# Lower-half state sums divided between two accumulators, the second begun on ScalarE at state 3, with the gt ring cut to three slots and its start-up aliases moved

A Trainium2 kernel in raw Bass, reviewed for correctness before it was run.

## The reference

~~~python
import numpy as np
import jax
import jax.numpy as jnp
def _softmax(x, axis=-1):
    return jax.nn.softmax(x, axis=axis)
def _gelu(x):
    return jax.nn.gelu(x, approximate=True)
def _silu(x):
    return jax.nn.silu(x)
def _sigmoid(x):
    return jax.nn.sigmoid(x)
def _layernorm(x, axis=-1, eps=1e-05):
    m = jnp.mean(x, axis=axis, keepdims=True)
    v = jnp.var(x, axis=axis, keepdims=True)
    return (x - m) / jnp.sqrt(v + eps)
def _scatter_add(tgt, idx, src, axis=0):
    return tgt.at[idx].add(src)
def _segment_sum(src, seg, n):
    return jax.ops.segment_sum(src, seg, n)
kernel_name = 'mk_seq_postln_d1_jaxref_r4_5884d6'
def setup_inputs(seed: int=0):
    np.random.seed(seed)
    _w = jnp.asarray
    def _L0_attn_setup():
        import jax, jax.numpy as jnp
        import numpy as np
        D_MODEL = 256
        N_STATE = 16
        D_INNER = 2 * D_MODEL
        DT_RANK = (D_MODEL + 15) // 16
        K_CONV = 4
        B, L = (1, 256)
        def _causal_dw_conv(x, w, b):
            K = w.shape[1]
            xp = jnp.pad(x, ((0, 0), (K - 1, 0), (0, 0)))
            Lx = x.shape[1]
            out = b
            for k in range(K):
                out = out + xp[:, k:k + Lx, :] * w[:, k]
            return out
        def _selective_scan(u, delta, A, Bm, Cm, D):
            dA = jnp.exp(delta[..., None] * A)
            dBu = delta[..., None] * Bm[:, :, None, :] * u[..., None]
            dA_t = jnp.moveaxis(dA, 1, 0)
            dBu_t = jnp.moveaxis(dBu, 1, 0)
            C_t = jnp.moveaxis(Cm, 1, 0)
            def step(h, inp):
                dA_i, dBu_i, C_i = inp
                h = dA_i * h + dBu_i
                y = jnp.einsum('bdn,bn->bd', h, C_i)
                return (h, y)
            h0 = jnp.zeros(u.shape[:1] + A.shape, dtype=u.dtype)
            _, ys = jax.lax.scan(step, h0, (dA_t, dBu_t, C_t))
            y = jnp.moveaxis(ys, 0, 1)
            return y + u * D
        key = jax.random.key(seed)
        ks = jax.random.split(key, 9)
        s = lambda fan_in: 1.0 / np.sqrt(fan_in)
        x = jax.random.normal(ks[0], (B, L, D_MODEL), dtype=jnp.float32)
        W_in = jax.random.normal(ks[1], (D_MODEL, 2 * D_INNER), dtype=jnp.float32) * s(D_MODEL)
        conv_w = jax.random.normal(ks[2], (D_INNER, K_CONV), dtype=jnp.float32) * s(K_CONV)
        conv_b = jnp.zeros((D_INNER,), dtype=jnp.float32)
        W_x = jax.random.normal(ks[3], (D_INNER, DT_RANK + 2 * N_STATE), dtype=jnp.float32) * s(D_INNER)
        W_dt = jax.random.normal(ks[4], (DT_RANK, D_INNER), dtype=jnp.float32) * s(DT_RANK)
        b_dt = jax.random.normal(ks[5], (D_INNER,), dtype=jnp.float32) * 0.01
        A_log = jnp.log(jnp.broadcast_to(jnp.arange(1, N_STATE + 1, dtype=jnp.float32), (D_INNER, N_STATE)))
        D = jnp.ones((D_INNER,), dtype=jnp.float32)
        W_out = jax.random.normal(ks[6], (D_INNER, D_MODEL), dtype=jnp.float32) * s(D_INNER)
        return {'x': x, 'W_in': W_in, 'conv_w': conv_w, 'conv_b': conv_b, 'W_x': W_x, 'W_dt': W_dt, 'b_dt': b_dt, 'A_log': A_log, 'D': D, 'W_out': W_out}
    _L0_attn_in = _L0_attn_setup()
    def _L0_ffn_setup():
        import jax, jax.numpy as jnp
        import numpy as np
        DIM = 256
        HIDDEN = 768
        SCALE = 1.0 / 127.0
        def _dequant(w_int, dtype):
            return w_int.astype(dtype) * jnp.asarray(SCALE, dtype)
        key = jax.random.key(seed)
        k_x, k_g, k_u, k_d = jax.random.split(key, 4)
        x = jax.random.normal(k_x, (4, 512, DIM), dtype=jnp.float32)
        w_gate = jax.random.randint(k_g, (HIDDEN, DIM), -127, 128, dtype=jnp.int32)
        w_up = jax.random.randint(k_u, (HIDDEN, DIM), -127, 128, dtype=jnp.int32)
        w_down = jax.random.randint(k_d, (DIM, HIDDEN), -127, 128, dtype=jnp.int32)
        return {'x': x, 'w_gate': w_gate, 'w_up': w_up, 'w_down': w_down}
    _L0_ffn_in = _L0_ffn_setup()
    _d = {'L0_attn_x': _L0_attn_in['x'], 'L0_attn_W_in': _L0_attn_in['W_in'], 'L0_attn_conv_w': _L0_attn_in['conv_w'], 'L0_attn_conv_b': _L0_attn_in['conv_b'], 'L0_attn_W_x': _L0_attn_in['W_x'], 'L0_attn_W_dt': _L0_attn_in['W_dt'], 'L0_attn_b_dt': _L0_attn_in['b_dt'], 'L0_attn_A_log': _L0_attn_in['A_log'], 'L0_attn_D': _L0_attn_in['D'], 'L0_attn_W_out': _L0_attn_in['W_out'], 'L0_ffn_w_gate': _L0_ffn_in['w_gate'], 'L0_ffn_w_up': _L0_ffn_in['w_up'], 'L0_ffn_w_down': _L0_ffn_in['w_down']}
    _x0 = _d['L0_attn_x']
    _d['L0_attn_x'] = jax.random.normal(jax.random.fold_in(jax.random.key(seed), 1), (4, 2048, 256), dtype=_x0.dtype)
    del _x0
    return _d
def reference(L0_attn_x, L0_attn_W_in, L0_attn_conv_w, L0_attn_conv_b, L0_attn_W_x, L0_attn_W_dt, L0_attn_b_dt, L0_attn_A_log, L0_attn_D, L0_attn_W_out, L0_ffn_w_gate, L0_ffn_w_up, L0_ffn_w_down):
    def _L0_attn_ref(x, W_in, conv_w, conv_b, W_x, W_dt, b_dt, A_log, D, W_out):
        import jax, jax.numpy as jnp
        import numpy as np
        D_MODEL = 256
        N_STATE = 16
        D_INNER = 2 * D_MODEL
        DT_RANK = (D_MODEL + 15) // 16
        K_CONV = 4
        B, L = (1, 256)
        def _causal_dw_conv(x, w, b):
            K = w.shape[1]
            xp = jnp.pad(x, ((0, 0), (K - 1, 0), (0, 0)))
            Lx = x.shape[1]
            out = b
            for k in range(K):
                out = out + xp[:, k:k + Lx, :] * w[:, k]
            return out
        def _selective_scan(u, delta, A, Bm, Cm, D):
            dA = jnp.exp(delta[..., None] * A)
            dBu = delta[..., None] * Bm[:, :, None, :] * u[..., None]
            dA_t = jnp.moveaxis(dA, 1, 0)
            dBu_t = jnp.moveaxis(dBu, 1, 0)
            C_t = jnp.moveaxis(Cm, 1, 0)
            def step(h, inp):
                dA_i, dBu_i, C_i = inp
                h = dA_i * h + dBu_i
                y = jnp.einsum('bdn,bn->bd', h, C_i)
                return (h, y)
            h0 = jnp.zeros(u.shape[:1] + A.shape, dtype=u.dtype)
            _, ys = jax.lax.scan(step, h0, (dA_t, dBu_t, C_t))
            y = jnp.moveaxis(ys, 0, 1)
            return y + u * D
        silu = jax.nn.silu
        x_and_res = x @ W_in
        x_in, res = jnp.split(x_and_res, 2, axis=-1)
        x_conv = silu(_causal_dw_conv(x_in, conv_w, conv_b))
        x_dbl = x_conv @ W_x
        dt, Bm, Cm = jnp.split(x_dbl, [DT_RANK, DT_RANK + N_STATE], axis=-1)
        delta = jax.nn.softplus(dt @ W_dt + b_dt)
        A = -jnp.exp(A_log)
        y = _selective_scan(x_conv, delta, A, Bm, Cm, D)
        return y * silu(res) @ W_out
    def _L0_ffn_ref(x, w_gate, w_up, w_down):
        import jax, jax.numpy as jnp
        import numpy as np
        DIM = 256
        HIDDEN = 768
        SCALE = 1.0 / 127.0
        def _dequant(w_int, dtype):
            return w_int.astype(dtype) * jnp.asarray(SCALE, dtype)
        wg = _dequant(w_gate, x.dtype)
        wu = _dequant(w_up, x.dtype)
        wd = _dequant(w_down, x.dtype)
        gate = jnp.einsum('bsd,hd->bsh', x, wg)
        up = jnp.einsum('bsd,hd->bsh', x, wu)
        h = jax.nn.silu(gate) * up
        return jnp.einsum('bsh,dh->bsd', h, wd)
    x = L0_attn_x
    x = _layernorm(x + _L0_attn_ref(x, L0_attn_W_in, L0_attn_conv_w, L0_attn_conv_b, L0_attn_W_x, L0_attn_W_dt, L0_attn_b_dt, L0_attn_A_log, L0_attn_D, L0_attn_W_out), axis=-1)
    x = _layernorm(x + _L0_ffn_ref(x, L0_ffn_w_gate, L0_ffn_w_up, L0_ffn_w_down), axis=-1)
    return x
_drawn_inputs = setup_inputs
def setup_inputs(seed=0):
    import zlib
    import numpy as np
    out = dict(_drawn_inputs(seed))
    spreads = {'L0_attn_conv_b': (0.0, 0.1), 'L0_attn_D': (1.0, 0.2)}
    factors = {'L0_attn_b_dt': 8.0}
    for name, (base, spread) in spreads.items():
        noise = np.random.default_rng([zlib.crc32(name.encode()), seed]).standard_normal(out[name].shape)
        drawn = base * np.exp(spread * noise) if base else spread * noise
        out[name] = jnp.asarray(drawn.astype(out[name].dtype))
    for name, factor in factors.items():
        out[name] = (out[name] * factor).astype(out[name].dtype)
    return out
~~~

## The kernel before

This version passed the check below.

Parts that the change does not touch are left out, as marked.

~~~python
from contextlib import ExitStack
import numpy as np
import concourse.bass as bass
from concourse import mybir
F32 = mybir.dt.float32
F32R = mybir.dt.float32r
F16 = mybir.dt.float16
I32 = mybir.dt.int32
ALU = mybir.AluOpType
ACT = mybir.ActivationFunctionType
P = 128
T = 512
TT = T // P
KCONV = 4
HALO = KCONV - 1
LN_EPS = 1e-5
W_SCALE = 1.0 / 127.0
EXP_SET = "natural_log_exp_and_others"
SILU_SET = "silu_and_others"
FILL_AT = {"xin0": (0, 0), "xin1": (1, 2), "xin2": (2, 2), "yt0": (6,), "xin3": (7, 7), "yt1": (8,),
           "o0": (9, 9, 11, 11), "conv0": (12,), "o1": (14, 14, 14, 14), "o2": (15, 15, 17, 17), "conv1": (16,),
           "o3": (19, 19, 19, 19), "conv2": (20,), "res0": (22, 22), "res1": (22, 23), "conv3": (25,),
           "res2": (26, 27), "res3": (27, 29), "x1t0": (28,), "x1t1": (31,), "gate0": (36, 37), "gate1": (37, 37),
           "gate2": (39, 39), "gate3": (39, 39), "gate4": (40, 41), "gate5": (42, 43), "dtb": (43, 44, 45, 45),
           "up0": (45, 46), "up1": (47, 47), "ct": (47,), "dt0": (47,), "up2": (49, 49), "up3": (49, 49),
           "dt1": (50,), "up4": (51, 51), "up5": (51, 51), "dt2": (52,), "down0": (53, 54, 54, 54, 54, 55),
           "down1": (55, 55, 56, 56, 58, 58), "dt3": (58,), "down2": (58, 59, 59, 59, 60, 60),
           "down3": (60, 62, 62, 62, 62, 63)}
FILLS = list(FILL_AT)
FRONT = ("xin", "conv", "res", "dtb", "ct", "dt")
F_FILLS = [name for name in FILLS if name.rstrip("0123456789") in FRONT]
K_FILLS = [name for name in FILLS if name not in F_FILLS]
NF, NK = len(F_FILLS), len(K_FILLS)
F_AT = {name: n for n, name in enumerate(F_FILLS)}
K_AT = {name: n for n, name in enumerate(K_FILLS)}
FILL_BANKS = 2
UPPER = LOWER = 2
TURN_AT, WEIGH_AT, ADD_AT, BACK_AT = (4, 4, 6, 7), (5, 7), (5, 7), (7, 9)
GT = 4
READ_AT = {"conv0": 14, "conv1": 20, "conv2": 22, "conv3": 26, "ct": 48, "down0": 55, "down1": 57, "down2": 63,
           "down3": 63, "dt0": 49, "dt1": 51, "dt2": 55, "dt3": 59, "dtb": 46, "gate0": 38, "gate1": 39, "gate2": 40,
           "gate3": 42, "gate4": 42, "gate5": 44, "o0": 12, "o1": 15, "o2": 18, "o3": 20, "res0": 24, "res1": 25,
           "res2": 28, "res3": 31, "up0": 47, "up1": 47, "up2": 49, "up3": 49, "up4": 51, "up5": 51, "x1t0": 30,
           "x1t1": 33, "xin0": 2, "xin1": 4, "xin2": 4, "xin3": 9, "yt0": 8, "yt1": 10}
BEAT = {"times u": [53, 55, 58, 63], "x1 low": [33, 34], "mean": [22, 65], "rstd": [23, 65], "shift": [26, 86],
        "norm": [29, 86], "silu uz": 35, "silu gate": 45, "y upper": [6, 6], "times z": [11, 12, 12, 15]}
FIRST_FILLS = ["xin0", "xin1", "xin2", "xin3", "conv2", "conv0", "conv1", "conv3", "dtb", "dt0", "dt1", "ct", "dt2", "dt3"]
FIRST_RES = ["gate0", "gate1", "gate2", "gate3"]
FIRST_CONVS = [2, 0, 1, 3]
DIAGONAL = FIRST_CONVS[0]
WARM = 20
CAST_AT, WEIGHT_PARTS = 13, 9
FIRST_AT = {name: n for n, name in enumerate(FIRST_FILLS)}
FIRST_BANKS = FILL_BANKS + 4
assert sorted(FIRST_FILLS + ["res0", "res1", "res2", "res3"]) == sorted(F_FILLS)
STORE_AT = max(BEAT["norm"][1] + 1 - 64, 0)
AHEAD = 2
SILUS = sorted(BEAT[name] for name in ("silu uz", "silu gate"))
SAVE_AT = 3
assert all(b - a > AHEAD + 1 for a, b in zip(SILUS, SILUS[1:]))
assert not [n for n, at in READ_AT.items() if n[:2] == "dt" and n != "dtb" and at - 1 in SILUS]
assert not [b for b in BEAT["rstd"] if b - 1 in SILUS or b - 65 in SILUS]
def due(names, beat):
    return [name for name in names if READ_AT[name] == beat]
def state_due(at, i, beat):
# ... lines 66 to 68 left out
    return (i, n) if n >= 0 else (i - 1, n + 16)
def in_steps(at, beat, first, last):
    return not (first if beat < at else last)
def tiles_due(kind, beat):
    return [n for n, at in enumerate(BEAT[kind]) if at == beat]
def mamba_swiglu(nc, x, x_t, w_in, conv_w, conv_b, w_x, w_dt, b_dt, a_log, d_skip, w_out, w_gate_t, w_up_t,
                 w_down_t, out):
    rows, DM = x.shape
    DI = w_out.shape[0]
    NS = a_log.shape[1]
    R = w_dt.shape[0]
    HID = w_down_t.shape[0]
    SEQ = 2048
    NCH = rows // T
    PER_SEQ = SEQ // T
    KK, DB, HB = DM // P, DI // P, HID // P
    NH = NS * DB
    NUP, NLOW = NS * UPPER, NS * LOWER
    NSUM = (NS - 1) * LOWER
    HALF = UPPER * P
    DP = DB // 2
    PIECE = 2
    NB = NS // PIECE
    assert conv_w.shape == (P, DI // (P // KCONV))
    assert PER_SEQ == 4
    assert DB == TT == UPPER + LOWER == 4 and KK == 2 and HB == 6 and NS == 16 and R == 16
    XB, XC = 32, 64
    XD = P
    GROUP = P // KCONV
    GROUPS = P // GROUP
    DBU = 4
# ... lines 100 to 102 left out
    b_rows = nc.dram_tensor("b_rows", [NS, T], F32, kind="Internal").ap()
    with ExitStack() as ctx:
        def sb(name, shape, dt=F32):
            return ctx.enter_context(nc.sbuf_tensor(name, shape, dt))
        def bank(name):
            return ctx.enter_context(nc.psum_tensor(name, [P, T], F32))
        def sem(name):
            return ctx.enter_context(nc.semaphore(name))
        win_s = sb("win_s", [P, KK, 2 * DI])
        wx_s = sb("wx_s", [P, DB, XD])
        ones_row = sb("ones_row", [XD, 1])
# ... lines 114 to 118 left out
        convb_s = sb("convb_s", [P, DB])
        a_s = sb("a_s", [P, DB, NS])
        d_s = sb("d_s", [P, DB])
        diag_d = sb("diag_d", [P, DB, P])
# ... lines 123 to 128 left out
        u = sb("u", [P, 2, DB, T])
        z = sb("z", [P, 2, DB, T])
        delta = sb("delta", [P, 2, DB, T])
        du = sb("du", [P, 2, DB, T])
        xd = sb("xd", [XD, T])
        ct = sb("ct", [P, 2, TT, NS])
        brep = sb("brep", [P, 2, PIECE, T])
        dbu = sb("dbu", [P, DBU, T])
        da_ahead = sb("da_ahead", [P, AHEAD, T])
        h = sb("h", [P, 2, DB, T + 1])
        carry = sb("carry", [P, NS, DB])
        acc = sb("acc", [P, 2, LOWER, DI])
        gt = sb("gt", [P, GT, DI])
        eye = gt[:, 0, 0:GROUP]
        convw_s = gt[:, 1, 0:DB * GROUPS].rearrange("p (m g) -> p m g", m=DB)
        direct_w = gt[:, 3, 0:KCONV]
        direct_d = gt[:, 2, :].rearrange("p (k d) -> p k d", k=KCONV)
        kb = sb("kb", [P, HB, T])
        xr = sb("xr", [P, 2, TT, DM])
        x1t = sb("x1t", [P, 2, KK, T], F32R)
        stats = sb("stats", [P, 6, TT])
        row_sum = stats[:, 0:2, :]
        neg_mean, sq, rstd, nmr = [stats[:, n, :] for n in range(2, 6)]
        da = [bank(f"da{n}") for n in range(2)]
        ht_upper, ht_lower = bank("ht_upper"), bank("ht_lower")
        y_upper = [bank(f"y_upper{n}") for n in range(2)]
        fill_banks = [bank(f"fill{n}") for n in range(FILL_BANKS)]
        win_loaded, res_loaded = sem("win_loaded"), sem("res_loaded")
# ... lines 157 to 161 left out
        da_ready, dbu_ready, h_ready = sem("da_ready"), sem("dbu_ready"), sem("h_ready")
        upper_turned, lower_turned = sem("upper_turned"), sem("lower_turned")
        gt_ready, gt_back, upper_done = sem("gt_ready"), sem("gt_back"), sem("upper_done")
        acc_begun, acc_done = sem("acc_begun"), sem("acc_done")
        carry_saved, zeros_set = sem("carry_saved"), sem("zeros_set")
        first_loaded = [sem(f"first_loaded{m}") for m in range(DB)]
# ... lines 168 to 191 left out
        def row_of_b(n):
            return acc[:, 0, n, 0:P]
        def high16(k):
            return kb[:, HB - KK + k, :].bitcast(F16)[:, 0:T]
        squares = kb[:, HB - 1, :].bitcast(mybir.dt.bfloat16).rearrange("p (t d) -> p t d", t=TT)
        def xt_place(c):
            return kb[:, 0:KK, :] if isinstance(c, int) and c == 1 else xt_s[:, :, :]
        def tap_rows(c, m, rows):
            if isinstance(c, int) and c == 0 and m:
                return h[rows, m // 2, :, 0:T]
            return xs[rows, :, :]
        def after(eng, semaphore, value):
            if not isinstance(value, int) or value > 0:
                eng.wait_ge(semaphore, value)
        def fill_bank(name):
            return fill_banks[FILLS.index(name) % FILL_BANKS]
        def front_bank(c, name):
            if isinstance(c, int) and c == 0:
                return (y_upper + fill_banks + [ht_upper, ht_lower])[FIRST_AT[name] % FIRST_BANKS]
            return fill_bank(name)
        def front_filled(c, name):
            if isinstance(c, int) and c == 0:
                return FIRST_AT[name] + 1
            return c * NF + (F_AT[name] + 1)
        def ahead(beat):
            for start in SILUS:
                if start < beat <= start + AHEAD:
                    return beat - start - 1
            return None
        def times_u(eng, unit, c, par, m):
# ... lines 222 to 228 left out
            unit.tensor_tensor(du[:, par, m, :], d, u[:, par, m, :], ALU.mult).then_inc(du_ready, 1)
        spare = da + fill_banks + [ht_upper, ht_lower] + y_upper
        DA0, DA1, FILL0, FILL1, HT0, HT1, TURN, YF = range(8)
        TAIL = {"y2": DA0, "y3": DA1, "o0": FILL1, "o1": HT0, "o2": HT1, "x0": YF, "o3": TURN,
# ... lines 233 to 235 left out
        LAST, LPAR = NCH - 1, (NCH - 1) % 2
        HALFT = T // 2
        NPAIR = HB // 2
        def tail_bank(name):
            return spare[TAIL[name]]
        def wait_tail(eng, name):
            eng.wait_ge(tail_filled, list(TAIL).index(name) + 1)
        def tile(t):
            return slice(t * P, (t + 1) * P)
        def half_of(t):
# ... lines 246 to 252 left out
        def _(sp):
# ... lines 254 to 270 left out
            def write_b(c):
                for half in range(2):
                    after(sp, b_loaded[half], 8 * NB * c)
                after(sp, xd_ready, 2 * c + 2)
                sp.dma_start(b_rows, xd[XB:XB + NS, :]).then_inc(b_written, 16)
            def spread_b(c, p, later=0):
                if p == 0:
# ... lines 278 to 286 left out
            w_in_v = w_in.rearrange("(k p) n -> p k n", p=P)
            sp.dma_start(win_s[:, :, 0:DI], w_in_v[:, :, 0:DI]).then_inc(win_loaded, 16)
            sp.dma_start(convw_s[:, :, :], conv_w.rearrange("p (m g) -> p m g", m=DB)).then_inc(conv_loaded, 16)
            sp.dma_start(convb_s[:, :], conv_b).then_inc(conv_loaded, 16)
            sp.dma_start(win_s[:, :, DI:2 * DI], w_in_v[:, :, DI:2 * DI]).then_inc(res_loaded, 16)
            w_x_v = w_x.rearrange("(m p) n -> p m n", p=P)
            sp.dma_start(wx_s[:, :, 0:R], w_x_v[:, :, 0:R]).then_inc(small_loaded, 16)
            sp.dma_start(wx_s[:, :, XB:XB + NS], w_x_v[:, :, R:R + NS]).then_inc(small_loaded, 16)
            sp.dma_start(wx_s[:, :, XC:XC + NS], w_x_v[:, :, R + NS:R + 2 * NS]).then_inc(small_loaded, 16)
            sp.wait_ge(wdt_zero, 1)
            sp.dma_start(wdt_s[0:R, :], w_dt).then_inc(small_loaded, 16)
# ... lines 298 to 305 left out
            for tile, w in ((integers(0), w_gate_t), (integers(1), w_up_t), (wd_s[:, :, :], w_down_t)):
                sp.dma_start(tile.bitcast(I32), w.rearrange("(k p) n -> p k n", p=P)).then_inc(w_loaded, 16)
            write_b(0)
            sp.wait_ge(b_written, 16)
# ... lines 310 to 312 left out
            SP_ORDER = [kind for _, kind in sorted(
# ... lines 314 to 351 left out
        def _(pe):
# ... lines 353 to 369 left out
            def wait_bank(i, name):
                if isinstance(i, int) and i == -1:
                    if FIRST_AT[name] >= FIRST_BANKS:
                        held = FIRST_FILLS[FIRST_AT[name] - FIRST_BANKS]
                        s, _, count = taken[held]
                        pe.wait_ge(s, FIRST_CONVS.index(int(held[-1])) + 1 if held[:4] == "conv" else count)
                    return
                n, back_by, seen = FILLS.index(name), 0, False
# ... lines 378 to 406 left out
            def conv(c, name, m):
                if isinstance(c, int) and c == 0:
                    pe.wait_ge(first_loaded[m], 16 * KCONV)
                else:
                    if m + 1 < DB:
                        pe.wait_ge(xin_ready, c * (DB + 1) + (m + 3))
                    pe.wait_ge(xs_loaded, 16 * KCONV * DB * (c - 1) + 16 * KCONV * (m + 1))
                wait_bank(c - 1, name)
                for g in range(GROUPS):
# ... lines 416 to 418 left out
            def direct_conv():
                wait_bank(-1, f"conv{DIAGONAL}")
                pe.wait_ge(direct_ready, KCONV)
                pe.wait_ge(xin_ready, DIAGONAL + 2)
                for k in range(KCONV):
# ... lines 424 to 438 left out
            def turn_c(c):
                pe.wait_ge(xd_ready, 2 * c + 2)
                wait_bank(c - 1, "ct")
                for t in range(TT):
                    mm = nc.tensor.transpose(front_bank(c, "ct")[:, t * NS:(t + 1) * NS],
                                             xd[XC:XC + NS, t * P:(t + 1) * P], ident[XC:XC + NS, XC:XC + NS])
                mm.then_inc(fp_ready, 1)
            def dt_proj(c, name, m):
                pe.wait_ge(xd_ready, 2 * c + 2)
                wait_bank(c - 1, name)
                more = len(FIRST_RES) if isinstance(c, int) and c == 0 and name == FIRST_FILLS[-1] else 0
                nc.tensor.matmul(front_bank(c, name)[:, :], wdt_s[:, m * P:(m + 1) * P], xd[:, :],
                                 start=True, stop=True).then_inc(fp_ready, 1 + more)
            def turn_sum(c, name, par, pair):
                wait_bank(c + 1, name)
                for k in range(2):
                    skip(fill_bank(name), par, 2 * pair + k, slice(HALF, T), k == 0)
                pe.wait_ge(acc_done, (c + 1) * NSUM)
                for k in range(2):
                    for t in range(LOWER):
                        m = 2 * pair + k
                        mm = turn_onto(fill_bank(name)[:, k * HALF + t * P:k * HALF + (t + 1) * P],
                                       acc[:, par, t, m * P:(m + 1) * P], k == 1 and t == LOWER - 1)
                mm.then_inc(kp_ready, 1)
            def turn_onto(dst, block, last):
                return nc.tensor.matmul(dst, lhsT=block, rhs=ident[:, :], is_transpose=True, start=False, stop=last,
                                        skip_group_check=True)
            def skip(bank, par, m, times, begins):
                nc.tensor.matmul(bank[:, m % 2 * HALF:(m % 2 + 1) * HALF], diag_d[:, m, :], u[:, par, m, times],
                                 start=begins, stop=False, skip_group_check=True)
            def out_proj(c, name, t, m):
                pe.wait_ge(upper_done if t < UPPER else lower_done, c * DP + m // 2 + 1)
                if m == 0:
                    wait_bank(c + 1, name)
                mm = nc.tensor.matmul(fill_bank(name)[:, 0:DM], kb[:, m, t * P:(t + 1) * P], wout_s[:, m, :],
                                      start=(m == 0), stop=(m == DB - 1))
                if m == DB - 1:
                    mm.then_inc(kp_ready, 1)
            def turn_x1(c, name, par, k):
                wait_bank(c + 1, name)
                for t in range(TT):
                    pe.wait_ge(x1_ready, c * TT + t + 1)
                    mm = nc.tensor.transpose(fill_bank(name)[:, t * P:(t + 1) * P],
                                             xr[:, par, t, k * P:(k + 1) * P], ident[:, :])
                mm.then_inc(kp_ready, 1)
# ... lines 484 to 515 left out
            def fill(i, par, beat, front, back):
                for name, beats in FILL_AT.items():
# ... lines 518 to 524 left out
                    for part, at in enumerate(beats):
# ... lines 526 to 533 left out
                        elif kind == "dtb":
                            dt_b(i + 1, par, part)
                        elif kind == "ct":
                            turn_c(i + 1)
                        elif kind == "dt":
# ... lines 539 to 549 left out
                        else:
                            down(i - 1, name, n, part)
            def turn(bank, n, t):
                for m in range(DB):
                    mm = nc.tensor.transpose(bank[:, m * P:(m + 1) * P], h[:, n % 2, m, t * P:(t + 1) * P], ident[:, :])
                return mm
            def turn_upper(i, n, k):
                pe.wait_ge(h_ready, i * NH + (n + 1) * DB)
                after(pe, gt_ready, i * NUP + n * UPPER + k)
                turn(ht_upper, n, k).then_inc(upper_turned, 1)
            def turn_lower(i, n, k):
                pe.wait_ge(h_ready, i * NH + (n + 1) * DB)
                before = n * LOWER + k - 1
                if 0 <= before < LOWER:
                    pe.wait_ge(acc_begun, i * LOWER + before + 1)
                else:
                    after(pe, acc_done, i * NSUM + max(before - LOWER + 1, 0))
                turn(ht_lower, n, UPPER + k).then_inc(lower_turned, 1)
            def turn_back(i, par, n, k):
                if n == 0 and k == 0:
                    after(pe, upper_copied, i * DP)
                pe.wait_ge(gt_ready, i * NUP + n * UPPER + k + 1)
                for m in range(DB):
                    mm = nc.tensor.matmul(y_upper[m // 2][:, (m % 2) * HALF + k * P:(m % 2) * HALF + (k + 1) * P],
                                          lhsT=gt[:, (n * UPPER + k) % GT, m * P:(m + 1) * P], rhs=ident[:, :],
                                          is_transpose=True, start=(n == 0 and k == 0 and m % 2 == 0),
                                          stop=(n == NS - 1 and k == UPPER - 1 and m % 2 == 1),
                                          skip_group_check=True)
                mm.then_inc(gt_back, 1)
                if k == 0 and 0 < n <= DB:
                    skip(y_upper[(n - 1) // 2], par, n - 1, slice(0, HALF), False)
            def turns(i, par, beat, first, last):
                for j, at in enumerate(TURN_AT + BACK_AT):
                    due_now = state_due(at, i, beat)
                    if due_now is None or not in_steps(at, beat, first, last):
                        continue
                    c, n = due_now
# ... lines 587 to 627 left out
            def step(i, par):
                first, last = [isinstance(i, int) and i == c for c in (0, NCH - 1)]
                if isinstance(i, int) and i == 1:
                    pe.wait_ge(w_loaded, 16 * 4)
                    pe.wait_ge(w_ready, WEIGHT_PARTS)
                for beat in range(NH):
                    turns(i, par, beat, first, False)
                    fill(i, 1 - par, beat, not last, not first)
                    if not (isinstance(i, int) and i + 2 >= NCH):
                        fill_ahead(i, beat)
            steps(step)
            def tail_skip(name, k):
                for m in range(DB):
                    nc.tensor.matmul(tail_bank(name)[:, tile(m)], diag_d[:, m, :], u[:, LPAR, m, tile(UPPER + k)],
                                     start=(m == 0), stop=False, skip_group_check=True)
            for beat in range(NH):
                if state_due(BACK_AT[1], NCH, beat) == (LAST, NS - 1):
                    pe.wait_ge(h_ready, NCH * NH)
                    for k in range(LOWER):
                        tail_skip(f"y{UPPER + k}", k)
                turns(NCH, NCH % 2, beat, False, True)
            def tail_turn_y(name, k):
                pe.wait_ge(acc_done, NCH * NSUM - (LOWER - 1 - k))
                for m in range(DB):
                    mm = turn_onto(tail_bank(name)[:, tile(m)], acc[:, LPAR, k, tile(m)], m == DB - 1)
                mm.then_inc(tail_filled, 1)
            def tail_out(name, t):
                pe.wait_ge(y_tile, t + 1)
                for m in range(DB):
                    mm = nc.tensor.matmul(tail_bank(name)[:, 0:DM], kb[:, m, tile(t)], wout_s[:, m, :],
                                          start=(m == 0), stop=(m == DB - 1))
                mm.then_inc(tail_filled, 1)
            def tail_turn_x1(name, half):
                pe.wait_ge(x1_ready, LAST * TT + 2 * half + 2)
                for k in range(KK):
                    for t in range(2):
                        mm = nc.tensor.transpose(tail_bank(name)[:, tile(2 * k + t)],
                                                 xr[:, LPAR, 2 * half + t, tile(k)], ident[:, :])
                mm.then_inc(tail_filled, 1)
            def tail_hidden(name, w, half, pair):
                pe.wait_ge(high_ready, LAST * KK + half + 1)
                pe.wait_ge(low_ready, LAST * KK + half + 1)
                for j in range(2):
                    for k in range(KK):
                        for part in range(2):
                            mm = nc.tensor.matmul(tail_bank(name)[:, half_of(j)], w[:, k, tile(2 * pair + j)],
                                                  x1t[:, part, k, half_of(half)], start=(k == 0 and part == 0),
                                                  stop=(k == KK - 1 and part == 1))
# ... lines 676 to 684 left out
            for name in TAIL:
# ... lines 686 to 689 left out
                elif kind == "o":
                    if n == 1:
                        pe.wait_ge(gt_ready, NCH * NUP)
                    elif n == 2:
                        pe.wait_ge(acc_done, NCH * NSUM)
                    tail_out(name, n)
                elif kind == "x":
# ... lines 697 to 710 left out
        def _(act):
# ... lines 712 to 719 left out
            def read_front(c, par, names):
                for name in names:
# ... lines 722 to 743 left out
                    else:
# ... lines 745 to 749 left out
                        act.wait_ge(softplus_step, done + 1)
                        nc.scalar.activation(d, d, ACT.Exp, scale=-1.0).then_inc(softplus_step, 1)
                        act.wait_ge(softplus_step, done + 2)
                        nc.scalar.activation(d, d, ACT.Ln, bias=1.0).then_inc(softplus_step, 1)
# ... lines 754 to 771 left out
            def reciprocal_std(c, par, which):
# ... lines 773 to 783 left out
                act.wait_ge(rstd_step, 2 * (2 * c + which) + 1)
                nc.scalar.activation(rstd[:, :], rstd[:, :], ACT.Exp, scale=-0.5).then_inc(rstd_step, 1)
            def copy_y(pair, times, y):
                return copy(kb[:, 2 * pair:2 * pair + 2, times], y.rearrange("p (m t) -> p m t", m=2))
            def back(c, par, beat):
                for pair in tiles_due("y upper", beat):
                    act.wait_ge(res2_done, TT * (c + 1))
                    act.wait_ge(gt_back, (c + 1) * NUP)
                    copy_y(pair, slice(0, HALF), y_upper[pair]).then_inc(upper_copied, 1)
                for name in due(K_FILLS, beat):
                    n = int(name[-1])
                    b = fill_bank(name)
                    if name[:2] == "yt":
                        act.wait_ge(kp_ready, c * NK + K_AT[name] + 1)
                        copy_y(n, slice(HALF, T), b).then_inc(lower_copied, 1)
                    elif name[:3] == "x1t":
                        act.wait_ge(kp_ready, c * NK + K_AT[name] + 1)
# ... lines 801 to 808 left out
            def tail_std(which, t):
# ... lines 810 to 820 left out
                act.wait_ge(rstd_step, 2 * (2 * LAST + k) + 1)
                nc.scalar.activation(rstd[:, t:t + 1], rstd[:, t:t + 1], ACT.Exp, scale=-0.5).then_inc(rstd_step, 1)
            def tail_cut(half):
                wait_tail(act, f"x{half}")
                copy(tail_high(half), tail_bank(f"x{half}").rearrange("p (k t) -> p k t", k=KK)).then_inc(high_cut, 1)
                act.wait_ge(high_cut, LAST * KK + half + 1)
                copy(x1t[:, 0, :, half_of(half)], tail_high(half)).then_inc(high_ready, 1)
# ... lines 828 to 838 left out
            def exp(i, par, beat):
# ... lines 840 to 843 left out
                if slot is None:
                    dst, used = da[beat % 2], beat - 2
                    while ahead(used) is not None:
                        used -= 2
                else:
                    dst = da_ahead[:, slot, :]
                    window = SILUS.index(beat - slot - 1)
                    used = (SILUS[window - 1] - (0 if window else NH)) + 1 + slot
                after(act, h_ready, i * NH + used + 1)
                nc.scalar.activation(dst[:, :], delta[:, par, m, :], ACT.Exp, scale=a_s[:, m, n:n + 1])\
                    .then_inc(da_ready, 1)
            def weigh(i, par, n, k):
                if n == 0:
                    act.wait_ge(ct_ready, i + 1)
                act.wait_ge(upper_turned, i * NUP + n * UPPER + k + 1)
                after(act, gt_back, i * NUP + n * UPPER + k + 1 - GT)
                nc.scalar.activation(gt[:, (n * UPPER + k) % GT, :], ht_upper[:, :], ACT.Copy, scale=ct[:, par, k, n:n + 1])\
                    .then_inc(gt_ready, 1)
            def begin_sum(i, par, k):
                act.wait_ge(ct_ready, i + 1)
                act.wait_ge(lower_turned, i * NLOW + k + 1)
                nc.scalar.activation(acc[:, par, k, :], ht_lower[:, :], ACT.Copy, scale=ct[:, par, UPPER + k, 0:1])\
                    .then_inc(acc_begun, 1)
            def sums(i, par, beat, first, last):
                for k in range(2):
                    due_now = state_due(WEIGH_AT[k], i, beat)
                    if due_now is not None and in_steps(WEIGH_AT[k], beat, first, last):
                        c, n = due_now
                        weigh(c, par if beat >= WEIGH_AT[k] else 1 - par, n, k)
                    if beat == ADD_AT[k] and not last:
                        begin_sum(i, par, k)
            for g in range(GROUPS):
                act.dma_start(direct_w[slice(g, P, GROUPS), :],
                              conv_w.rearrange("(j k) n -> n j k", k=KCONV)[DIAGONAL * GROUPS + g],
                              allow_slow_non_contiguous=True).then_inc(direct_loaded, 16)
            nc.scalar.preload_act_table_set(SILU_SET)
            act.wait_ge(conv_loaded, 32)
            act.wait_ge(tiles_set, 5)
            copy(xin[:, :, 0:HALO], xin[:, :, T:T + HALO]).then_inc(xin_ready, 1)
            read_front(0, 0, ["xin0"])
            for m in FIRST_CONVS[1:]:
                act.wait_ge(xin_ready, m + 2)
                for k in range(1, KCONV, 2):
                    act.dma_start(tap_rows(0, m, slice(k, P, KCONV)), xin[:, m, k:k + T]).then_inc(first_loaded[m], 16)
            for m in FIRST_CONVS:
                act.wait_ge(fp_ready, front_filled(0, f"conv{m}"))
# ... lines 890 to 893 left out
            nc.scalar.activation(a_s[:, :, :], a_s[:, :, :], ACT.Exp).then_inc(a_exp, 1)
            read_front(0, 0, ["dtb", "dt0", "dt1", "ct"])
            act.wait_ge(a_ready, 1)
            act.wait_ge(b_loaded[0], 16)
# ... lines 898 to 901 left out
            def step(i, par):
                first, last = [isinstance(i, int) and i == c for c in (0, NCH - 1)]
                for beat in range(NH):
# ... lines 905 to 913 left out
                    if first:
                        for m, name in enumerate(FIRST_RES):
                            if READ_AT[name] == beat:
                                act.wait_ge(first_res_ready, m + 1)
                                copy(z[:, 0, m, :], fill_bank(name)[:, :]).then_inc(first_res_raw, 1)
                    if beat in SILUS:
                        for b in range(beat + 1, beat + 1 + AHEAD):
# ... lines 921 to 954 left out
        def _(pool):
# ... lines 956 to 993 left out
            def times_z(c, par, k):
                if k < DP:
                    pool.wait_ge(z_ready, max(c + 1, 2))
                    pool.wait_ge(upper_copied, c * DP + k + 1)
                else:
# ... lines 999 to 1039 left out
        def _(dve):
# ... lines 1041 to 1080 left out
            def tail_residual(which, t):
# ... lines 1082 to 1085 left out
                elif t == 0:
                    dve.wait_ge(xr_loaded[LPAR], 8 * (LAST - LPAR) + 16)
                    dve.wait_ge(nmr_ready, 2 * LAST)
                wait_tail(dve, name)
# ... lines 1090 to 1096 left out
            def tail_norm(which, t):
                dve.wait_ge(mean_ready, 2 * LAST + which * TT + t + 1)
                dve.wait_ge(rstd_step, 2 * (2 * LAST + which * TT + t + 1))
                nc.vector.tensor_scalar(xr[:, LPAR, t, :], xr[:, LPAR, t, :], neg_mean[:, t:t + 1], rstd[:, t:t + 1],
                                        ALU.add, ALU.mult).then_inc((x1_ready, o_ready)[which], 1)
            def tail_low(half):
                dve.wait_ge(high_cut, LAST * KK + half + 1)
                nc.vector.tensor_tensor(x1t[:, 1, :, half_of(half)],
                                        tail_bank(f"x{half}").rearrange("p (k t) -> p k t", k=KK), tail_high(half),
                                        ALU.subtract).then_inc(low_ready, 1)
            def tail_hid(half, pair):
# ... lines 1108 to 1110 left out
                wait_tail(dve, name)
                nc.vector.scalar_tensor_tensor(out=hid, in0=tail_bank(name).rearrange("p (n t) -> p n t", n=2),
                                               scalar=W_SCALE, in1=hid, op0=ALU.mult, op1=ALU.mult)\
                    .then_inc(hid_ready, 1)
            def scan(i, beat):
                n, m = beat // DB, beat % DB
                slot = ahead(beat)
                dve.wait_ge(da_ready, i * NH + beat + 1)
                dve.wait_ge(dbu_ready, i * NH + beat + 1)
                after(dve, lower_turned, i * NLOW + (n - 1) * LOWER)
                after(dve, carry_saved, i * NS + n - 1)
                nc.vector.tensor_tensor_scan(h[:, n % 2, m, 0:T], da[beat % 2][:, :] if slot is None
                                             else da_ahead[:, slot, :], dbu[:, beat % DBU, :],
                                             carry[:, n, m:m + 1], ALU.mult, ALU.add).then_inc(h_ready, 1)
            def sum_states(i, par, n, k):
                if n == 0:
                    return
                dve.wait_ge(lower_turned, i * NLOW + n * LOWER + k + 1)
                if n == 1:
                    dve.wait_ge(acc_begun, i * LOWER + k + 1)
                else:
                    dve.wait_ge(acc_done, i * NSUM + (n - 2) * LOWER + k + 1)
                nc.vector.scalar_tensor_tensor(out=acc[:, par, k, :], in0=ht_lower[:, :],
                                               scalar=ct[:, par, UPPER + k, n:n + 1], in1=acc[:, par, k, :],
                                               op0=ALU.mult, op1=ALU.add).then_inc(acc_done, 1)
            def sums(i, par, beat, first, last):
                for k in range(2):
                    due_now = state_due(ADD_AT[k], i, beat)
                    if due_now is not None and in_steps(ADD_AT[k], beat, first, last):
                        c, n = due_now
                        sum_states(c, par if beat >= ADD_AT[k] else 1 - par, n, k)
            nc.vector.memset(wdt_s[:, :], 0.0).then_inc(wdt_zero, 1)
            nc.vector.memset(carry[:, :, :], 0.0).then_inc(tiles_set, 1)
            nc.vector.memset(xin[:, :, T:T + 2 * HALO], 0.0).then_inc(tiles_set, 1)
            nc.vector.memset(wx_s[:, :, R:XB], 0.0).then_inc(tiles_set, 1)
            nc.vector.memset(wx_s[:, :, XB + NS:XC], 0.0)
            nc.vector.memset(wx_s[:, :, XC + NS:XD], 0.0).then_inc(tiles_set, 1)
            nc.vector.memset(ones_row[:, :], 0.0).then_inc(ones_set, 1)
            dve.wait_ge(ones_set, 1)
# ... lines 1150 to 1173 left out
            for k in range(KCONV):
                nc.vector.tensor_scalar(direct_d[:, k, :].rearrange("p (g j) -> p g j", g=GROUPS),
                                        ident[:, :].rearrange("p (j g) -> p g j", g=GROUPS),
                                        direct_w[:, k:k + 1], None, ALU.mult).then_inc(direct_ready, 1)
            first_xin(2)
            first_xin(3)
            for n in range(PIECE):
                nc.vector.tensor_copy(row_of_b(n), ident[:, XB + n:XB + n + 1].broadcast_to([P, P])).then_inc(rows_set, 1)
            def first_u(m):
                d = delta[:, 0, m, :]
                dve.wait_ge(softplus_step, 3 * (m + 1))
                nc.vector.scalar_tensor_tensor(out=d, in0=front_bank(0, f"dt{m}")[:, :], scalar=0.0, in1=d,
                                               op0=ALU.max, op1=ALU.add).then_inc(delta_ready, 1)
                dve.wait_ge(delta_ready, m + 1)
                dve.wait_ge(conv_raw, FIRST_CONVS.index(m) + 1)
# ... lines 1189 to 1242 left out
def kernel(L0_attn_x, L0_attn_W_in, L0_attn_conv_w, L0_attn_conv_b, L0_attn_W_x, L0_attn_W_dt, L0_attn_b_dt,
# ... lines 1244 to 1261 left out
    args = [nc.dram_tensor(name, a.shape, mb.dt.from_np(a.dtype), kind="ExternalInput").ap()
            for name, a in arrays.items()]
    out = nc.dram_tensor("out", rows.shape, mb.dt.from_np(rows.dtype), kind="ExternalOutput").ap()
# ... lines 1265 to 1268 left out
~~~

## The change

The change takes one more state's addition off VectorE. ScalarE starts a second partial sum in `acc_late` at state `SPLIT = 3` with a scaled copy, as it already did for state 0, and VectorE adds the remaining states. TensorE then transposes both partial sums onto the same PSUM columns, so joining them costs no vector instruction. Part of the space for `acc_late` comes from cutting the `gt` ring to three slots and moving `direct_w` into unused columns of slot 1.

~~~diff
--- before.py
+++ after.py
@@ -35,9 +35,10 @@
 K_AT = {name: n for n, name in enumerate(K_FILLS)}
 FILL_BANKS = 2
 UPPER = LOWER = 2
 TURN_AT, WEIGH_AT, ADD_AT, BACK_AT = (4, 4, 6, 7), (5, 7), (5, 7), (7, 9)
-GT = 4
+GT = 3
+SPLIT = 3
 READ_AT = {"conv0": 14, "conv1": 20, "conv2": 22, "conv3": 26, "ct": 48, "down0": 55, "down1": 57, "down2": 63,
            "down3": 63, "dt0": 49, "dt1": 51, "dt2": 55, "dt3": 59, "dtb": 46, "gate0": 38, "gate1": 39, "gate2": 40,
            "gate3": 42, "gate4": 42, "gate5": 44, "o0": 12, "o1": 15, "o2": 18, "o3": 20, "res0": 24, "res1": 25,
            "res2": 28, "res3": 31, "up0": 47, "up1": 47, "up2": 49, "up3": 49, "up4": 51, "up5": 51, "x1t0": 30,
@@ -83,9 +84,9 @@
     PER_SEQ = SEQ // T
     KK, DB, HB = DM // P, DI // P, HID // P
     NH = NS * DB
     NUP, NLOW = NS * UPPER, NS * LOWER
-    NSUM = (NS - 1) * LOWER
+    NSUM = (NS - 2) * LOWER
     HALF = UPPER * P
     DP = DB // 2
     PIECE = 2
     NB = NS // PIECE
@@ -137,12 +138,13 @@
         da_ahead = sb("da_ahead", [P, AHEAD, T])
         h = sb("h", [P, 2, DB, T + 1])
         carry = sb("carry", [P, NS, DB])
         acc = sb("acc", [P, 2, LOWER, DI])
+        acc_late = sb("acc_late", [P, LOWER, DI])
         gt = sb("gt", [P, GT, DI])
         eye = gt[:, 0, 0:GROUP]
         convw_s = gt[:, 1, 0:DB * GROUPS].rearrange("p (m g) -> p m g", m=DB)
-        direct_w = gt[:, 3, 0:KCONV]
+        direct_w = gt[:, 1, DI - KCONV:DI]
         direct_d = gt[:, 2, :].rearrange("p (k d) -> p k d", k=KCONV)
         kb = sb("kb", [P, HB, T])
         xr = sb("xr", [P, 2, TT, DM])
         x1t = sb("x1t", [P, 2, KK, T], F32R)
@@ -202,8 +204,14 @@
             return xs[rows, :, :]
         def after(eng, semaphore, value):
             if not isinstance(value, int) or value > 0:
                 eng.wait_ge(semaphore, value)
+        def sum_of(par, n, k):
+            return acc[:, par, k, :] if n < SPLIT else acc_late[:, k, :]
+        def added(i, n, k):
+            return i * NSUM + (n - 1 - (n > SPLIT)) * LOWER + k + 1
+        def begun(i, n, k):
+            return (2 * i + (n == SPLIT)) * LOWER + k + 1
         def fill_bank(name):
             return fill_banks[FILLS.index(name) % FILL_BANKS]
         def front_bank(c, name):
             if isinstance(c, int) and c == 0:
@@ -456,10 +464,11 @@
                 pe.wait_ge(acc_done, (c + 1) * NSUM)
                 for k in range(2):
                     for t in range(LOWER):
                         m = 2 * pair + k
-                        mm = turn_onto(fill_bank(name)[:, k * HALF + t * P:k * HALF + (t + 1) * P],
-                                       acc[:, par, t, m * P:(m + 1) * P], k == 1 and t == LOWER - 1)
+                        for n in (0, SPLIT):
+                            mm = turn_onto(fill_bank(name)[:, k * HALF + t * P:k * HALF + (t + 1) * P],
+                                           sum_of(par, n, t)[:, m * P:(m + 1) * P], k == 1 and t == LOWER - 1 and n > 0)
                 mm.then_inc(kp_ready, 1)
             def turn_onto(dst, block, last):
                 return nc.tensor.matmul(dst, lhsT=block, rhs=ident[:, :], is_transpose=True, start=False, stop=last,
                                         skip_group_check=True)
@@ -558,13 +567,13 @@
                 after(pe, gt_ready, i * NUP + n * UPPER + k)
                 turn(ht_upper, n, k).then_inc(upper_turned, 1)
             def turn_lower(i, n, k):
                 pe.wait_ge(h_ready, i * NH + (n + 1) * DB)
-                before = n * LOWER + k - 1
-                if 0 <= before < LOWER:
-                    pe.wait_ge(acc_begun, i * LOWER + before + 1)
+                j, held, nk = (i, n, k - 1) if k else (i, n - 1, LOWER - 1) if n else (i - 1, NS - 1, LOWER - 1)
+                if held in (0, SPLIT):
+                    pe.wait_ge(acc_begun, begun(j, held, nk))
                 else:
-                    after(pe, acc_done, i * NSUM + max(before - LOWER + 1, 0))
+                    after(pe, acc_done, added(j, held, nk))
                 turn(ht_lower, n, UPPER + k).then_inc(lower_turned, 1)
             def turn_back(i, par, n, k):
                 if n == 0 and k == 0:
                     after(pe, upper_copied, i * DP)
@@ -648,9 +657,10 @@
                 turns(NCH, NCH % 2, beat, False, True)
             def tail_turn_y(name, k):
                 pe.wait_ge(acc_done, NCH * NSUM - (LOWER - 1 - k))
                 for m in range(DB):
-                    mm = turn_onto(tail_bank(name)[:, tile(m)], acc[:, LPAR, k, tile(m)], m == DB - 1)
+                    for n in (0, SPLIT):
+                        mm = turn_onto(tail_bank(name)[:, tile(m)], sum_of(LPAR, n, k)[:, tile(m)], m == DB - 1 and n > 0)
                 mm.then_inc(tail_filled, 1)
             def tail_out(name, t):
                 pe.wait_ge(y_tile, t + 1)
                 for m in range(DB):
@@ -858,21 +868,22 @@
                 act.wait_ge(upper_turned, i * NUP + n * UPPER + k + 1)
                 after(act, gt_back, i * NUP + n * UPPER + k + 1 - GT)
                 nc.scalar.activation(gt[:, (n * UPPER + k) % GT, :], ht_upper[:, :], ACT.Copy, scale=ct[:, par, k, n:n + 1])\
                     .then_inc(gt_ready, 1)
-            def begin_sum(i, par, k):
+            def begin_sum(i, par, n, k):
                 act.wait_ge(ct_ready, i + 1)
-                act.wait_ge(lower_turned, i * NLOW + k + 1)
-                nc.scalar.activation(acc[:, par, k, :], ht_lower[:, :], ACT.Copy, scale=ct[:, par, UPPER + k, 0:1])\
+                act.wait_ge(lower_turned, i * NLOW + n * LOWER + k + 1)
+                nc.scalar.activation(sum_of(par, n, k), ht_lower[:, :], ACT.Copy, scale=ct[:, par, UPPER + k, n:n + 1])\
                     .then_inc(acc_begun, 1)
             def sums(i, par, beat, first, last):
                 for k in range(2):
                     due_now = state_due(WEIGH_AT[k], i, beat)
                     if due_now is not None and in_steps(WEIGH_AT[k], beat, first, last):
                         c, n = due_now
                         weigh(c, par if beat >= WEIGH_AT[k] else 1 - par, n, k)
-                    if beat == ADD_AT[k] and not last:
-                        begin_sum(i, par, k)
+                    for n in (0, SPLIT):
+                        if beat == ADD_AT[k] + 4 * n and not last:
+                            begin_sum(i, par, n, k)
             for g in range(GROUPS):
                 act.dma_start(direct_w[slice(g, P, GROUPS), :],
                               conv_w.rearrange("(j k) n -> n j k", k=KCONV)[DIAGONAL * GROUPS + g],
                               allow_slow_non_contiguous=True).then_inc(direct_loaded, 16)
@@ -1122,17 +1133,17 @@
                 nc.vector.tensor_tensor_scan(h[:, n % 2, m, 0:T], da[beat % 2][:, :] if slot is None
                                              else da_ahead[:, slot, :], dbu[:, beat % DBU, :],
                                              carry[:, n, m:m + 1], ALU.mult, ALU.add).then_inc(h_ready, 1)
             def sum_states(i, par, n, k):
-                if n == 0:
+                if n in (0, SPLIT):
                     return
                 dve.wait_ge(lower_turned, i * NLOW + n * LOWER + k + 1)
-                if n == 1:
-                    dve.wait_ge(acc_begun, i * LOWER + k + 1)
+                if n - 1 in (0, SPLIT):
+                    dve.wait_ge(acc_begun, begun(i, n - 1, k))
                 else:
-                    dve.wait_ge(acc_done, i * NSUM + (n - 2) * LOWER + k + 1)
-                nc.vector.scalar_tensor_tensor(out=acc[:, par, k, :], in0=ht_lower[:, :],
-                                               scalar=ct[:, par, UPPER + k, n:n + 1], in1=acc[:, par, k, :],
+                    dve.wait_ge(acc_done, added(i, n - 1, k))
+                nc.vector.scalar_tensor_tensor(out=sum_of(par, n, k), in0=ht_lower[:, :],
+                                               scalar=ct[:, par, UPPER + k, n:n + 1], in1=sum_of(par, n, k),
                                                op0=ALU.mult, op1=ALU.add).then_inc(acc_done, 1)
             def sums(i, par, beat, first, last):
                 for k in range(2):
                     due_now = state_due(ADD_AT[k], i, beat)
~~~

## The check

The check is the build for the chip, then a run in the instruction-level simulator with its race detector on. The run must end, and the outputs must be finite and agree with the reference within bounds. The ways it can end:

A. it passes
B. a data race: two accesses to the same memory (SBUF, PSUM or DRAM) that nothing orders, a PSUM bank conflict among them
C. a semaphore race: a wait that different increments can meet, or an increment or clear that is not ordered with a wait and can change what the wait sees
D. deadlock or hang: instructions wait on each other for ever, whether the build finds the cycle, the simulator stops, or the run times out
E. NaN or inf turns up in an output or on the way
F. wrong values: finite, but they differ from the reference by more than the check allows
G. a read of memory that was never written or still holds another tile's data, or an access out of bounds
H. the build refuses the kernel: no space, an operand or instruction that the hardware rules do not allow, or a check of the builder such as low-precision accumulation
I. the chip stops the program with an error

## The review, before the run

**gt ring, least trusted.** Slots are numbered within a chunk, `(n * UPPER + k) % GT`. With `NUP` = 32, 32 % 4 = 0 but 32 % 3 = 2.
- At a chunk boundary, weights 30 and 31 use slots 0 and 1, and the next chunk's weights 0 and 1 use slots 0 and 1 again. The reuse distance there is two, not three.
- The wait `i * NUP + n * UPPER + k + 1 - GT` then proves only 30 (or 31) turn-backs of the old chunk, one short each time. It does not protect these slots.
- The other wait does. `weigh` also waits for `upper_turned`. On TensorE, turn-back (15,0) falls at beat 7+60-64 = 3, before `turn_upper` (0,0) at beat 4.
- Turn-back (15,1) falls at beat 5, before `turn_upper` (0,1) at beat 6. The Trainium skill's TensorE page says matmuls complete in program order, so the old reads are over.
- This assumes `TURN_AT` (4,4,6,7) reads upper0, lower0, upper1, lower1, and the dispatch is hidden. It fits the single `ht_upper` bank and `WEIGH_AT`/`ADD_AT` of (5,7). If both upper turns sat at beat 4, slot 1 would race.
- Inside a chunk the distance is three and the wait is exact. `weigh` (n,0) needs turn-back (n-2,1) at beat 4n+1, and `weigh` (n,1) needs (n-1,0) at 4n+3. Both precede the weigh, so there is no cycle.

**acc_late has one buffer.** Chunk c is read by `turn_sum` in the next step at beats 6 and 8. The next write is `begin_sum` at beats 17 and 19. ScalarE has by then waited on `kp_ready` for yt0 and yt1 (read at 8 and 10), and on `lower_turned` from beat 16. Safe. `acc` keeps its two parities.

**Counts.**
- `acc_begun` rises four per chunk, at beats 5, 7, 17, 19. `begun` gives 4i+1, 4i+2, 4i+3, 4i+4 in that order.
- `acc_done` rises 28 per chunk. `added` gives 1–4 for n = 1, 2; 5–6 for n = 4; 27–28 for n = 15. This matches `NSUM`.
- First trip: `added(-1, 15, 1)` = -28+26+2 = 0, and `after` skips it.
- Tail: `NCH * NSUM - (LOWER - 1 - k)` names state 15, tile k. Its adds follow every earlier add, and n = 4 waited on `acc_begun`, so both partial sums are covered.

**ht_lower bank.** Each `turn_lower` waits on whoever read the bank last: ScalarE for states 0 and 3, VectorE otherwise. (3,0) waits for add (2,1); (4,0) waits for begin (3,1). ScalarE and VectorE never read it together.

**Deadlock.** Scan 20 needs lower turn (3,1) at PE beat 19, which needs begin (3,0) at ACT beat 17. That needs lower turn (3,0) at PE beat 16, which needs add (2,1) at DVE beat 15. The chain only goes backwards.

**PSUM accumulation.** `skip` opens the bank and every `turn_onto` has `start=False`. These are fp32 transposes, and the passing kernel already accumulated such transposes in `y_upper`. `stop` falls on the final one. All 512 columns of `acc_late` are written by the ScalarE copy before any read, so there is no uninitialised read.

**Start-up aliases.** `convw_s` uses columns 0–15 of slot 1 and `direct_w` columns 508–511, so they are disjoint. The last reader of `direct_w` is VectorE, ordered through `direct_ready`, the direct convolution and `fp_ready` before ScalarE's second weigh. No visible line uses slot 3.

**Space.** Per partition, 4096 bytes are added and 2048 freed. A tally of the visible tiles, with guesses for the hidden ones, lands just under 208 KiB. This is tight and cannot be closed from the visible text.

**Numerics.** Only the fp32 addition order changes.

Chances: A 0.79, B 0.06, C 0.01, D 0.03, E 0.01, F 0.02, G 0.01, H 0.06, I 0.01.

Forecast: A

## The result

The version passed the check. It also gave the right result on a Trainium2 chip.

## Which parts matter

Each of these was run through the same check:

- the change without its part at lines 460 to 566 (from `mm = turn_onto(fill_bank(name)[:, k * HALF + t * P:k * HALF + (t + 1) `) of the kernel before: deadlocked ("DeadlockException: Deadlock detected! / simulate(): machine quiescent with 41 timeline(s) still parked — deadlock: /   core 0 I-1057: parked on DeviceAcquire { device: Engine { engine: PE, component: WAIT_STAGE }, role: OTHER, parts: DeviceParts { mask: 65535, mode: 0 } }")

## Why

The version passed, so the build found room for `acc_late` and the race detector accepted the schedule it ran.

**Handing on `ht_lower`.** One bank carries every lower turn, and the engine that reads it now changes at state 3. `turn_lower` names the last reader with `j, held, nk = ...`. It waits on `begun(j, held, nk)` for states 0 and 3, and on `added(j, held, nk)` otherwise. For (3,1) that is `acc_begun` 3 in chunk 0. For (4,0) it is `acc_begun` 4, and for (5,0) it is `acc_done` 6.

The leave-out run decides this place. With lines 460 to 566 as before, it deadlocked, and the message shows I-1057 parked on acquiring the PE wait stage. Counting chunk 0 with the old lines gives the following.
- `turn_lower(0, 3, 1)` has `before` = 6 and waits for `acc_done` 5. States 1 and 2 supply only four adds, and VectorE now returns early at state 3. The fifth add is therefore (4,0).
- In code order on VectorE, the scan of beat 20 comes before that add, which is at beat 21. The scan needs `lower_turned` 8, which is the increment of lower turn (3,1) itself. The add needs `lower_turned` 9, from a turn that follows (3,1) on TensorE.
- So TensorE stands at (3,1) waiting for the add, and VectorE stands at the scan before it, waiting for (3,1).

The printed message does not tie I-1057 to this turn; the tie comes from the count. The left-out part also holds the `turn_sum` edit. That edit adds only matmuls and no wait, so it does not explain the hang. Leaving it out alone would drop `acc_late` from the yt sums (not run).

**Semaphore totals.** `NSUM` = 28 matches the adds per chunk. `added` ends at 28 for state 15, tile 1, and the next chunk's first turn waits for 28 times its index. Keeping 15 states in `NSUM` would ask for increments that never come (not run).

**One `acc_late` for both parities.** TensorE reads chunk c's sum in the fills yt0 and yt1, at beats 6 and 8 of the next step. ScalarE reads those fills at beats 8 and 10 after `act.wait_ge(kp_ready, c * NK + K_AT[name] + 1)`. It rewrites `acc_late` only at beats 17 and 19. A second start at a beat before those waits would lose this order (not run).

**The `gt` ring at chunk boundaries.** Since 32 % 3 = 2, the `gt_back` wait in `weigh` is one short for weights 0 and 1 of a new chunk. Two other lines cover it.
- Slot 0: `weigh` waits for `upper_turned`. No entry of `TURN_AT` is below 4, and turn-back (15,0) falls at beat 3 of the same step. Matmuls finish in program order, as the Trainium skill's page "TensorE: Matmul & The Clock Gate" states.
- Slot 1: at beat 6 ScalarE runs `act.wait_ge(gt_back, (c + 1) * NUP)` for the previous chunk's upper y, before weight 1 at beat 7. With "y upper" moved past beat 7, slot 1 would rest on the order of the turns alone (not run).

**Joining the sums.** `skip` opens the bank, both transposes use `start=False`, and `stop` falls on the last one (`n > 0`). The tail does the same in `tail_turn_y`, after `tail_skip` has opened its bank.

No run left out `GT = 3`, the moved `direct_w` or the tail edit, so these rest on reading and on the pass as a whole. How much space remains is not shown.

## On a chip

The result states that this version also gave the right values on a Trainium2 chip. A simulator pass alone would leave open whether real PSUM state adds the second transpose onto the first: the Trainium skill's page "PSUM — Partial Sum Buffer" says a matmul without `first_mm` adds only where the written bit is set, and that a mistake there raises no error. The code clears the bits through `skip` with `begins`, and in the tail through `tail_skip` with `start=(m == 0)`, and the chip run agrees with that.

## The review in hindsight

The forecast was right. The deciding step was the trace "Scan 20 needs lower turn (3,1) at PE beat 19, which needs begin (3,0) at ACT beat 17", together with the count that `NSUM` equals 28 adds. The leave-out run hung once the old turn waits came back, and the count places that hang at this same turn.

There is one real flaw. The review wrote "If both upper turns sat at beat 4, slot 1 would race", and rested slot 1 on the hidden dispatch of `TURN_AT`. The printed `back` closes it without that. ScalarE waits `act.wait_ge(gt_back, (c + 1) * NUP)` at beat 6, because `"y upper": [6, 6]`, and writes weight 1 at beat 7 on the same engine. Listing every wait ScalarE passes before beat 7 would have shown it.

The doubt about space was fairly stated as open, and the build settled it.

## What to carry to other kernels

When one step of a counted chain moves to another engine, recompute every wait that used the old count, and name for each reuse of the buffer which engine read it last. In the run above, the old turn waits against the new add counts hung the kernel. When a ring's length no longer divides the uses per trip, recount the reuse distance across the trip boundary, and look for other waits on the writing engine that cover the shortfall before calling it a race.
